# A change to a kernel

A Trainium2 kernel in raw Bass. Each change is traced through the code before it is run; then its result is given, and at the end why.

## The inputs

From the reference program:

~~~python
kernel_name = 'mk_adaln_d1_jaxref_r4_863b99'
~~~

The reference program's inputs, by name, type and shape:

~~~text
L0_attn_x: float32 [8, 1024, 256]
L0_attn_wq: float32 [256, 256]
L0_attn_wk_a: float32 [64, 256]
L0_attn_wk_b: float32 [256, 64]
L0_attn_wv_a: float32 [64, 256]
L0_attn_wv_b: float32 [256, 64]
L0_attn_wo: float32 [256, 256]
L0_ffn_wqkv: float32 [2, 256, 1536]
L0_ffn_q_scale: float32 [2, 64]
L0_ffn_k_scale: float32 [2, 64]
L0_ffn_wo: float32 [2, 512, 256]
L0_ffn_ln_g: float32 [2, 256]
L0_ffn_ln_b: float32 [2, 256]
L0_ffn_w1: float32 [2, 256, 1364]
L0_ffn_b1: float32 [2, 1364]
L0_ffn_w2: float32 [2, 682, 256]
L0_ffn_b2: float32 [2, 256]
L0_c: float32 [8, 256]
L0_wmod: float32 [256, 1536]
~~~

## The kernel

This version passes the check below. Parts that the changes do not touch are left out, as marked.

~~~python
from contextlib import ExitStack
import numpy as np
import concourse.bass as bass
from concourse import mybir
ALU = mybir.AluOpType
ACT = mybir.ActivationFunctionType
AX = mybir.AxisListType
F32 = mybir.dt.float32
BF16 = mybir.dt.bfloat16
F32R = mybir.dt.float32r
I32 = mybir.dt.int32
P = 128
B, N, D = 8, 1024, 256
KT = D // P
NH, HD = 16, 16
LAT = 64
DEPTH, HEADS, DH = 2, 8, 64
WIN = 128
NW = N // WIN
INNER = HEADS * DH
HID = D * 4 * 2 // 3
HB = -(-HID // P)
HL = HID - (HB - 1) * P
QK_SCALE = 8.0
LN_EPS = 1e-5
NORM_FLOOR = 1e-24
CT = 4
CH = CT * P
NC = B * N // CH
MASKED = 3.0e38
# ... lines 31 to 39 left out
RSQRT_INCS = 1 + 3 * RSQRT_STEPS
# ... lines 41 to 44 left out
    def __init__(self, sem, per=1):
        self.sem, self.per, self.k = sem, per, 0
    def upto(self, n, c=None):
        return n * self.per + (self.per if c is None else c)
# ... lines 49 to 65 left out
        self.sems, self.per = sems, per
    def upto(self, n):
        return n // len(self.sems) * self.per + self.per
def constants():
# ... lines 70 to 74 left out
    half = np.arange(0, DH, 2, dtype=f)
# ... lines 76 to 85 left out
    trig = np.concatenate([c * xs * f(-QK_SCALE), c / xs, s * xs * f(-QK_SCALE), s / xs], -1).astype(f)
    trig = trig.reshape(NW, P, 4 * DH)
# ... lines 88 to 90 left out
    mask = np.stack([np.concatenate([prev if w else np.full((P, P), MASKED), own], 1) for w in range(2)])
    return {"ident": ident, "rope": rope, "trig": trig, "mask": mask.astype(f)}
def build(nc, a, out):
    with ExitStack() as ctx:
# ... lines 95 to 100 left out
        x1_d = dram("x1_d", [B, N, D])
        lo_d = [dram(f"lo{s}_d", [B, N, P]) for s in range(2 * DEPTH)]
        hi_d = [dram(f"hi{s}_d", [B, 1 + N, P]) for s in range(2 * DEPTH)]
        trig_d = dram("trig_d", [DEPTH, NW, P, 4 * DH])
        ident = ctx.enter_context(nc.sbuf_tensor("ident", [P, P], F32))
        identb = ctx.enter_context(nc.sbuf_tensor("identb", [P, P], BF16))
        with ExitStack() as first:
            w = {
                "wq": first.enter_context(nc.sbuf_tensor("wqT", [P, KT, D], F32)),
                "wa": first.enter_context(nc.sbuf_tensor("waT", [P, KT, P], F32)),
                "wkb": first.enter_context(nc.sbuf_tensor("wkbT", [P, D], F32)),
                "wvb": first.enter_context(nc.sbuf_tensor("wvbT", [P, D], F32)),
                "wo": first.enter_context(nc.sbuf_tensor("woT", [P, KT, D], F32)),
# ... lines 114 to 128 left out
def rows(x, n):
    flat = x.rearrange("b n c -> (b n) c").rearrange("(q t p) c -> q p t c", p=P, t=CT)
    return flat[bass.ds(n, 1)].rearrange("q p t c -> (q p) t c")
def shifted(x, n, unit):
    per = N // unit
    flat = x[bass.ds(n // per, 1), bass.ds((n % per) * unit, unit), :]
    return flat.rearrange("b (t p) c -> p (b t) c", p=P)
def padded(x, n, unit):
    per = N // unit
    flat = x[bass.ds(n // per, 1), bass.ds((n % per) * unit + 1, unit), :]
    return flat.rearrange("b (t p) c -> p (b t) c", p=P)
def setup(nc, a, ident, identb, w, mod_d, trig_d, hi_d):
    with ExitStack() as ctx:
        def sb(name, shape, dt=F32):
            return ctx.enter_context(nc.sbuf_tensor(name, shape, dt))
        def sem(name):
            return ctx.enter_context(nc.semaphore(name))
# ... lines 146 to 158 left out
        trig = sb("trig_base", [P, NW, 4 * DH])
# ... lines 160 to 163 left out
        loaded, turned, steps, silu, stored = (sem("set_loaded"), sem("set_turned"), sem("set_steps"),
# ... lines 165 to 167 left out
        with nc.Block() as block:
            @block.sync
            def _(sp):
                def load(dst, src):
                    sp.dma_start(dst, src).then_inc(loaded, 16)
                    n_loads[0] += 16
# ... lines 174 to 231 left out
            def _(dve):
# ... lines 233 to 268 left out
                link(nc.vector.tensor_copy(w["wo"][:].rearrange("p k n -> p (k n)"), ps[1][:]))
                link(nc.vector.tensor_copy(w["wa"][:].rearrange("p k n -> p (k n)"), ps[2][:, 0:D]))
# ... lines 271 to 274 left out
                scale, gate = mods[:, 1:6:3, :], mods[:, 2:6:3, :]
# ... lines 276 to 282 left out
def layer_norm_steps(nc, dve, chain, n, steps, x, stats, mv, ve, rstd, tmp):
# ... lines 284 to 298 left out
LN_INCS = 3 + RSQRT_INCS
def projections(nc, x, ident, w, mod_d, parts_d, v_d):
    with ExitStack() as ctx:
        def sb(name, shape, dt=F32):
            return ctx.enter_context(nc.sbuf_tensor(name, shape, dt))
        def sig(name, per=1):
            return Signal(ctx.enter_context(nc.semaphore("pj_" + name)), per)
        def arrivals(name, per, bufs=2):
            return Arrivals([ctx.enter_context(nc.semaphore(f"pj_{name}{p}")) for p in range(bufs)], per)
        R = 4
        xt = sb("pj_x", [P, R, CT, D])
        mrow = sb("pj_mod", [P, R, 2, D])
        stats, mv = sb("pj_stats", [P, CT, 6]), sb("pj_mv", [P, CT, 2])
        ve, rstd, tmp = sb("pj_ve", [P, CT]), sb("pj_rstd", [P, CT]), sb("pj_tmp", [P, CT])
        xn = sb("pj_xn", [P, 2, CT, D])
        hm = sb("pj_hm", [P, 2, CT, D])
# ... lines 315 to 324 left out
        chain = sig("chain", LN_INCS)
        normed = sig("normed")
        modded = sig("modded", 2)
# ... lines 328 to 335 left out
        stored = arrivals("stored", 16 * 7)
# ... lines 337 to 353 left out
        def later(n):
            return not isinstance(n, int) or n >= 2
        def again(n):
            return not isinstance(n, int) or n >= 1
        with nc.Block() as block:
            @block.sync
            def _(sp):
                def load(n, p):
                    if not isinstance(n, int):
                        sp.wait_ge(normed.sem, normed.upto(n - R))
                        sp.wait_ge(modded.sem, modded.upto(n - R))
                    sp.dma_start(xt[:, p], rows(x, n)).then_inc(loaded.sems[p], 16)
                    src = mod_d[bass.ds(n // 2, 1), 0:2, :].to_broadcast([P, 2, D])
                    sp.dma_start(mrow[:, p], src).then_inc(loaded.sems[p], 16)
                def store(n, p):
                    sp.wait_ge(lows.sem, lows.upto(n))
                    for qk in range(2):
                        for part in range(3):
                            dst = parts_d[qk, part].rearrange("(m p) b t -> p m b t", p=P)
                            dst = dst[:, :, bass.ds(n // 2, 1), bass.ds((n % 2) * CH, CH)]
                            sp.dma_start(dst.rearrange("p m b t -> p m (b t)"),
                                         parts[:, p, qk, part]).then_inc(stored.sems[p], 16)
                    sp.wait_ge(v_ready.sem, v_ready.upto(n))
                    sp.dma_start(rows(v_d, n), vs[:, p].rearrange("p t h c -> p t (h c)")).then_inc(stored.sems[p], 16)
# ... lines 378 to 388 left out
            def _(dve):
                nc.vector.memset(vs[:, :, :, :, HD:2 * HD], 1.0).then_inc(ones.sem, 1)
                def stats_of(n, r, steps):
                    if steps[0] == 0:
                        dve.wait_ge(loaded.sems[r], loaded.upto(n))
                    layer_norm_steps(nc, dve, chain, n, steps, xt[:, r], stats, mv, ve[:], rstd[:], tmp[:])
                def normalize(n, r):
                    dve.wait_ge(chain.sem, chain.upto(n))
                    if later(n):
                        dve.wait_ge(modded.sem, modded.upto(n - 2, 1))
                    for t in range(CT):
                        last = nc.vector.tensor_scalar(xn[:, r % 2, t, :], xt[:, r, t, :], mv[:, t, 0:1],
                                                       rstd[:, t:t + 1], ALU.subtract, ALU.mult)
                    last.then_inc(normed.sem, 1)
# ... lines 403 to 450 left out
                def body(n, r, following=True):
                    third(n, r % 2, 0)
                    third(n, r % 2, 1)
                    if following:
                        modulate(n + 2, (r + 2) % R)
# ... lines 456 to 474 left out
                        last = nc.tensor.matmul(pL[:, 0, :], w["wa"][:, k, :], hT[:, p, k, :],
                                                start=(k == 0), stop=(k == KT - 1))
# ... lines 477 to 531 left out
def full_attention(nc, ident, identb, parts_d, v_d, att_d):
# ... lines 533 to 540 left out
    with ExitStack() as ctx:
        def sb(name, shape, dt=F32):
            return ctx.enter_context(nc.sbuf_tensor(name, shape, dt))
        def sem(name):
            return ctx.enter_context(nc.semaphore("fa_" + name))
# ... lines 546 to 570 left out
        stored = Signal(sem("stored"), 16)
# ... lines 572 to 600 left out
        def drive(eng, body):
            body(0, 0)
            with eng.Fori(0, LOOPS) as i:
                for j in range(NB):
                    body(i * NB + 1 + j, (1 + j) % NB)
            for n in range(1 + LOOPS * NB, GROUPS):
                body(n, n % NB)
# ... lines 608 to 611 left out
        with nc.Block() as block:
            @block.sync
            def _(sp):
                def load(n, s):
# ... lines 616 to 634 left out
                def store(n):
                    sp.wait_ge(row_free, divided(n))
                    b, g = n // NG, n % NG
                    dst = att_d[bass.ds(b, 1), :, bass.ds(g * (GH * HD), GH * HD)]
                    sp.dma_start(dst.rearrange("b (k p) c -> p (b k) c", p=P), att[:]).then_inc(stored.sem, 16)
# ... lines 640 to 643 left out
                def body(n, s):
                    if not is_first(n):
                        if not (isinstance(n, int) and n + 2 >= GROUPS):
                            load(n + 2, (s + 2) % NB)
                        store(n - 1)
                    if not is_last(n):
                        max_rows(n + 1, (s + 1) % NB)
# ... lines 651 to 654 left out
            def _(pe):
# ... lines 656 to 716 left out
                def body(n, s):
                    use[0], use[1], use[2] = first_use(n), tile_of(n, s, 0), 0
                    for k in range(KB):
                        rows = step_rows(n, s, k)
# ... lines 721 to 762 left out
            def _(dve):
# ... lines 764 to 811 left out
                def body(n, s):
                    use[0], use[1], use[2] = first_use(n), tile_of(n, s, 0), 0
                    for k in range(KB):
                        rows = step_rows(n, s, k)
# ... lines 816 to 829 left out
def attention_out(nc, x, ident, w, mod_d, att_d, x1_d, lo_dst, hi_dst):
    with ExitStack() as ctx:
        def sb(name, shape, dt=F32):
            return ctx.enter_context(nc.sbuf_tensor(name, shape, dt))
        def sig(name, per=1):
            return Signal(ctx.enter_context(nc.semaphore("ao_" + name)), per)
        def arrivals(name, per, bufs=2):
            return Arrivals([ctx.enter_context(nc.semaphore(f"ao_{name}{p}")) for p in range(bufs)], per)
        R = 4
        at = sb("ao_att", [P, R, CT, D])
# ... lines 840 to 846 stand in the diff
        hm = sb("ao_hm", [P, 2, CT, D])
        pT = ctx.enter_context(nc.psum_tensor("ao_pT", [P, KT, CH], F32))
        pY = ctx.enter_context(nc.psum_tensor("ao_pY", [P, CT, D], F32))
        loaded = arrivals("loaded", 48, R)
        turned, aT_ready, projected = sig("turned"), sig("aT_ready"), sig("projected")
        gated = sig("gated", 2)
# ... lines 853 to 859 stand in the diff
            return not isinstance(n, int) or n >= 1
        def drive(eng, body):
            for n in range(R):
                body(n, n)
            with eng.Fori(1, NC // R) as i:
                for r in range(R):
                    body(i * R + r, r)
        with nc.Block() as block:
            @block.sync
            def _(sp):
                def load(n, p):
                    if not isinstance(n, int):
                        sp.wait_ge(modded.sem, modded.upto(n - R))
                    sp.dma_start(at[:, p], rows(att_d, n)).then_inc(loaded.sems[p], 16)
# ... lines 874 to 895 stand in the diff
                    pe.wait_ge(loaded.sems[r], loaded.upto(n))
# ... lines 897 to 904 left out
                    if again(n):
                        pe.wait_ge(gated.sem, gated.upto(n - 1, 1))
                    for t in range(CT):
                        for k in range(KT):
                            last = nc.tensor.matmul(pY[:, t, :], aT[:, k, t * P:(t + 1) * P], w["wo"][:, k, :],
                                                    start=(k == 0), stop=(k == KT - 1))
                    last.then_inc(projected.sem, 1)
                drive(pe, body)
            @block.scalar
            def _(act):
                def body(n, r):
                    act.wait_ge(turned.sem, turned.upto(n))
                    if again(n):
                        act.wait_ge(projected.sem, projected.upto(n - 1))
                    nc.scalar.copy(aT[:], pT[:]).then_inc(aT_ready.sem, 1)
# ... lines 920 to 945 stand in the diff
                    p = r % 2
                    pool.wait_ge(normed.sem, normed.upto(n))
                    for t_in, t_out, row, op in ((xn, xn, 2, ALU.mult), (xn, hm, 1, ALU.add)):
# ... lines 949 to 955 stand in the diff
                drive(pool, body)
def window_signals(nc, ctx):
    pairs = HEADS // 2
    per = dict(
        x_turned=1, x_high=1, xT_ready=1,
        qk_done=2, v_done=1, v_ready=1,
        squared=2, chain=4, newton=POOL_RSQRT_INCS, scaled=1, rotated=4,
# ... lines 963 to 967 left out
    signals = {name: Signal(ctx.enter_context(nc.semaphore("wa_" + name)), k) for name, k in per.items()}
    for name, bufs, k in (("x_in", WIN_BUFS, 48), ("stored", 2, 32)):
        signals[name] = Arrivals([ctx.enter_context(nc.semaphore(f"wa_{name}{p}")) for p in range(bufs)], k)
    return signals
def window_attention(nc, a, layer, ident, trig_d, src, dst, s):
    TILES = B * NW
    PAIRS = HEADS // 2
    R = WIN_BUFS
# ... lines 976 to 978 left out
    with ExitStack() as ctx:
        def sb(name, shape, dt=F32):
            return ctx.enter_context(nc.sbuf_tensor(f"wa{layer}_{name}", shape, dt))
        def pb(name, shape):
            return ctx.enter_context(nc.psum_tensor(f"wa{layer}_{name}", shape, F32))
        wqkv = sb("wqkv", [P, 2, KT, 3 * INNER], F32R)
        wo = sb("wo", [P, 2, INNER // P, D], F32R)
        wqkv_in = sb("wqkv_in", [P, KT, 3 * INNER])
        wo_in = sb("wo_in", [P, INNER // P, D])
        trig = sb("trig", [P, NW, 4, DH])
        mask = sb("mask", [P, 2, 2 * WIN])
# ... lines 990 to 1009 left out
        gate = sb("gate", [P, PAIRS])
        pQK, pV, pM = pb("pQK", [P, 2, INNER]), pb("pV", [P, INNER]), pb("pM", [P, 512])
        pS, pP, pO = pb("pS", [P, 2, 512]), pb("pP", [P, 512]), pb("pO", [P, PAIRS, P])
# ... lines 1013 to 1019 stand in the diff
        def early(n, k):
            return isinstance(n, int) and n < k
        def within(n):
            return not isinstance(n, int) or 0 <= n < TILES
        def fresh(n, hp):
            return early(n, 1) and layer == 0 and hp < 2
        def drive(eng, body):
            for i in range(NW):
                body(i, i)
            with eng.Fori(1, B) as b:
                for w in range(NW):
                    body(b * NW + w, w)
            for i in range(TILES, TILES + 3):
                body(i, i % NW)
# ... lines 1034 to 1045 stand in the diff
                    sp.dma_start(xs[:, r, 0, :], flat).then_inc(s["x_in"].sems[r], 16)
                    flat = hi_s[bass.ds(b, 1), bass.ds(t * P, P), :].rearrange("b p c -> (b p) c")
                    sp.dma_start(xs[:, r, 1, :], flat).then_inc(s["x_in"].sems[r], 16)
                    flat = hi_s[bass.ds(b, 1), bass.ds(t * P + 1, P), :].rearrange("b p c -> (b p) c")
                    sp.dma_start(xo[:, r, :], flat).then_inc(s["x_in"].sems[r], 16)
                def store(n, p):
                    sp.wait_ge(s["added"].sem, s["added"].upto(g(n)))
                    b, t = n // NW, n % NW
                    flat = lo_t[bass.ds(b, 1), bass.ds(t * P, P), :].rearrange("b p c -> (b p) c")
# ... lines 1055 to 1061 stand in the diff
                        store(i * R + r, r % 2)
                        load(i * R + R + r, r)
                for n in range(TILES - R, TILES):
                    store(n, n % 2)
                sp.wait_ge(s["stored"].sems[0], s["stored"].upto(g(TILES - 2)))
                sp.wait_ge(s["stored"].sems[1], s["stored"].upto(g(TILES - 1)))
            @block.tensor
            def _(pe):
# ... lines 1070 to 1076 left out
                def project(n, j):
                    if j == 2:
# ... lines 1079 to 1084 stand in the diff
                    for i, (k, x, y) in enumerate(products):
                        out = pQK[:, j, :] if j < 2 else pV[:]
                        last = nc.tensor.matmul(out, xT[:, x, k, :], wqkv[:, y, k, j * INNER:(j + 1) * INNER],
# ... lines 1088 to 1092 left out
                def turn_qk(n, j):
# ... lines 1094 to 1102 left out
                    for hp in range(PAIRS):
                        last = nc.tensor.transpose(dst[:, hp * P:(hp + 1) * P],
                                                   qn[:, j, 2 * hp:2 * hp + 2, :].rearrange("p h c -> p (h c)"),
# ... lines 1106 to 1111 stand in the diff
                    if not fresh(n, hp):
                        pe.wait_ge(s["masked"].sem, g(n) * PAIRS + hp - 1)
                    out = pS[:, hp % 2, :].rearrange("p (h w k) -> p h w k", h=2, w=2)
                    for w, kr in enumerate(((r - 1) % R, r % R)):
# ... lines 1116 to 1128 left out
                def values(n, r, hp):
# ... lines 1130 to 1132 left out
                    for w, kr in enumerate(((r - 1) % R, r % R)):
                        for hh in range(2):
                            last = nc.tensor.matmul(pO[hh * DH:(hh + 1) * DH, hp, :], V[:, kr, 2 * hp + hh, :],
# ... lines 1136 to 1149 stand in the diff
                    if within(att):
                        scores(att, r_att, 0)
# ... lines 1152 to 1183 left out
            def _(act):
# ... lines 1185 to 1192 left out
                        act.wait_ge(s["chain"].sem, s["chain"].upto(g(n - 1), j + 1))
# ... lines 1194 to 1224 left out
                def p_out(n, hp):
# ... lines 1226 to 1228 left out
                    nc.scalar.copy(pT[:, hp % 2].rearrange("p h w t -> p (h w t)"),
                                   pP[:]).then_inc(s["pT_ready"].sem, 1)
                def o_out(n):
                    act.wait_ge(s["summed"].sem, s["summed"].upto(g(n)))
                    if not early(n, 1):
                        act.wait_ge(s["projected"].sem, s["projected"].upto(g(n - 1)))
# ... lines 1235 to 1242 stand in the diff
                        x_out(new)
                    if within(end):
# ... lines 1245 to 1268 left out
            def _(pool):
                def weigh(n, p, hp):
# ... lines 1271 to 1273 left out
                    inv = ri[:, p, 2 * hp:2 * hp + 2].unsqueeze(2).to_broadcast([P, 2, 2 * WIN])
                    nc.gpsimd.tensor_tensor(pn[:, hp % 2], pr[:, hp % 2], inv, ALU.mult).then_inc(s["weighted"].sem, 1)
                def newton(n):
                    c = s["newton"]
                    pool.wait_ge(s["chain"].sem, s["chain"].upto(g(n)))
                    for k in range(POOL_RSQRT_INCS):
                        if k > 0:
                            pool.wait_ge(c.sem, c.upto(g(n), k))
# ... lines 1282 to 1287 stand in the diff
                        for hp in range(PAIRS):
                            weigh(i - 2, w % 2, hp)
                    if within(i):
                        newton(i)
                drive(pool, body)
            @block.vector
            def _(dve):
                nc.vector.memset(kT[:], 0.0).then_inc(zeroed, 1)
# ... lines 1296 to 1305 stand in the diff
                        dve.wait_ge(s["exped"].sem, g(n) * PAIRS + hp - 1)
                    nc.vector.memset(gate[:, hp:hp + 1], 0.0)
                    for hh in range(2):
                        h = 2 * hp + hh
                        last = nc.vector.tensor_tensor_reduce(
                            out=sm[:, hp % 2, hh, :], in0=pS[:, hp % 2, hh * 2 * WIN:(hh + 1) * 2 * WIN],
                            in1=mask[:, 0 if w == 0 else 1, :], scale=1.0, scalar=MASKED, op0=ALU.add, op1=ALU.min,
# ... lines 1313 to 1368 left out
                def add(n, r):
                    dve.wait_ge(s["projected"].sem, s["projected"].upto(g(n)))
                    dve.wait_ge(s["x_in"].sems[r], s["x_in"].upto(g(n)))
                    if not early(n, 2):
                        dve.wait_ge(s["stored"].sems[r % 2], s["stored"].upto(g(n - 2)))
                    nc.vector.tensor_tensor(x2[:, r % 2, 0, :], pY[:, 0:P], xs[:, r, 0, :], ALU.add)
                    nc.vector.tensor_tensor(x2[:, r % 2, 1, :], pY[:, P:D], xo[:, r, :],
                                            ALU.add).then_inc(s["added"].sem, 1)
# ... lines 1377 to 1412 left out
def ffn_signals(nc, ctx):
    per = dict(
        chain=LN_INCS, normed=1, biased=2, turned=1, hT_ready=2 * KT, h_split=1,
        gated=HB, lifted=HB, gelu=HB, mixed=HB, u_high=HB, u_split=HB, y_done=1, summed=1, scaled=1, final=1,
# ... lines 1417 to 1421 left out
def feed_forward(nc, a, layer, ident, src, dst, x1_d, mod_d, out, s):
# ... lines 1423 to 1425 left out
    with ExitStack() as ctx:
        def sb(name, shape, dt=F32):
            return ctx.enter_context(nc.sbuf_tensor(f"ff{layer}_{name}", shape, dt))
        w1 = sb("w1", [P, 2, KT, 2, HB * P], F32R)
        w2 = sb("w2", [P, 2, HB, D], F32R)
        w1_in = sb("w1_in", [P, KT, 2, HB * P])
        w2_in = sb("w2_in", [P, HB, D])
        b1 = sb("b1", [P, 2, HB])
        b2 = sb("b2", [P, D])
        lg, lb = sb("lg", [P, KT]), sb("lb", [P, KT])
# ... lines 1436 to 1438 left out
        stats, mv = sb("stats", [P, CT, 6]), sb("mv", [P, CT, 2])
        ve, rstd, tmp = sb("ve", [P, CT]), sb("rstd", [P, CT]), sb("tmp", [P, CT])
# ... lines 1441 to 1447 left out
        if final:
            x1 = sb("x1", [P, 2, CT, D])
# ... lines 1450 to 1452 left out
        pH = ctx.enter_context(nc.psum_tensor(f"ff{layer}_pH", [P, KT, CH], F32))
        pG = ctx.enter_context(nc.psum_tensor(f"ff{layer}_pG", [P, 2, CH], F32))
        pA = ctx.enter_context(nc.psum_tensor(f"ff{layer}_pA", [P, 2, CH], F32))
# ... lines 1456 to 1462 stand in the diff
            return n + base
        def early(n, k):
            return isinstance(n, int) and n < k
        def drive(eng, body):
            for n in range(2):
                body(n, n)
            with eng.Fori(1, NC // 2) as i:
                for p in range(2):
                    body(i * 2 + p, p)
# ... lines 1472 to 1498 stand in the diff
                        sp.wait_ge(s["biased"].sem, s["biased"].upto(g(n - 2)))
                    sp.dma_start(hx[:, p, :, 0:P], rows(lo_s, n)).then_inc(s["x_in"].sems[p], 16)
                    sp.dma_start(hx[:, p, :, P:D], shifted(hi_s, n, CH)).then_inc(s["x_in"].sems[p], 16)
                    sp.dma_start(xo[:, p], padded(hi_s, n, CH)).then_inc(s["x_in"].sems[p], 16)
                def load_last(n, p):
                    if not early(n, 2):
                        sp.wait_ge(s["final"].sem, s["final"].upto(n - 2))
                    sp.dma_start(x1[:, p], rows(x1_d, n)).then_inc(s["last_in"].sems[p], 16)
                    src_ = mod_d[bass.ds(n // 2, 1), 5, :].to_broadcast([P, D])
                    sp.dma_start(gb[:, p, :], src_).then_inc(s["last_in"].sems[p], 16)
                def store(n, p):
                    if final:
                        sp.wait_ge(s["final"].sem, s["final"].upto(n))
                        for half in range(2):
                            sp.dma_start(rows(out, n)[:, 2 * half:2 * half + 2],
                                         yo[:, p, 2 * half:2 * half + 2]).then_inc(s["stored"].sems[p], 16)
                    else:
                        sp.wait_ge(s["summed"].sem, s["summed"].upto(g(n)))
                        sp.dma_start(rows(dst[0], n), y[:, p, :, 0:P]).then_inc(s["stored"].sems[p], 16)
# ... lines 1518 to 1523 stand in the diff
                with sp.Fori(0, NC // 2 - 1) as i:
                    for p in range(2):
                        load(i * 2 + 2 + p, p)
                        store(i * 2 + p, p)
                        if final:
                            load_last(i * 2 + 2 + p, p)
                store(NC - 2, 0)
                store(NC - 1, 1)
                sp.wait_ge(s["stored"].sems[0], s["stored"].upto(g(NC - 2)))
                sp.wait_ge(s["stored"].sems[1], s["stored"].upto(g(NC - 1)))
            @block.vector
            def _(dve):
                nc.vector.memset(w1_in[:, :, :, full:HB * P], 0.0).then_inc(zeroed, 1)
                nc.vector.memset(w2_in[:, HB - 1, :], 0.0).then_inc(zeroed, 1)
                nc.vector.memset(b1[:], 0.0).then_inc(zeroed, 1)
# ... lines 1539 to 1566 left out
                def finish(n, p):
                    dve.wait_ge(s["y_done"].sem, s["y_done"].upto(g(n)))
                    dve.wait_ge(s["biased"].sem, s["biased"].upto(g(n)))
                    if not early(n, 2):
                        if final:
                            dve.wait_ge(s["final"].sem, s["final"].upto(n - 2))
                        else:
                            dve.wait_ge(s["stored"].sems[p], s["stored"].upto(g(n - 2)))
                    nc.vector.tensor_tensor(y[:, p], pY[:], xb[:, p], ALU.add).then_inc(s["summed"].sem, 1)
                NORM_PARTS = (range(0, 1), range(1, 4), range(4, 8), range(8, 12), range(12, LN_INCS + 1))
                def body(n, p, following=True):
                    for j in range(HB):
                        mix(n, j)
                        if following and j < len(NORM_PARTS):
                            norm(n + 1, 1 - p, NORM_PARTS[j])
                    if following:
                        split_h(n + 1, 1 - p)
                    finish(n, p)
# ... lines 1585 to 1593 stand in the diff
                    for p in range(2):
                        body(i * 2 + p, p)
                body(NC - 2, 0)
                body(NC - 1, 1, following=False)
# ... lines 1598 to 1603 stand in the diff
                        pool.wait_ge(s["summed"].sem, s["summed"].upto(g(n - 2)))
                    for half, x in ((0, hx[:, p, :, 0:P]), (1, xo[:, p])):
                        nc.gpsimd.tensor_tensor(xb[:, p, :, half * P:(half + 1) * P], x,
                                                b2[:, half * P:(half + 1) * P].unsqueeze(1).to_broadcast([P, CT, P]),
                                                ALU.add).then_inc(s["biased"].sem, 1)
                    for j in range(HB):
                        pool.wait_ge(s["u_high"].sem, s["u_high"].upto(g(n), j + 1))
                        nc.gpsimd.tensor_tensor(u[:, 1, j, :], uF[:, j % 2, :], u[:, 0, j, :].bitcast(F32),
                                                ALU.subtract).then_inc(s["u_split"].sem, 1)
                    if final:
# ... lines 1614 to 1617 left out
                        nc.gpsimd.tensor_tensor(yg[:], y[:, p], gb[:, p, :].unsqueeze(1).to_broadcast([P, CT, D]),
                                                ALU.mult).then_inc(s["scaled"].sem, 1)
                        pool.wait_ge(s["scaled"].sem, s["scaled"].upto(n))
                        if not early(n, 2):
                            pool.wait_ge(s["stored"].sems[p], s["stored"].upto(g(n - 2)))
# ... lines 1623 to 1625 left out
            def _(pe):
# ... lines 1627 to 1636 left out
                def up(n, p):
                    pe.wait_ge(s["h_split"].sem, s["h_split"].upto(g(n)))
                    for j in range(HB):
                        for half, ps, done, freed in ((1, pG, "gated", "gelu"), (0, pA, "lifted", "mixed")):
                            if not (early(n, 1) and layer == 0 and j < 2):
                                pe.wait_ge(s[freed].sem, g(n) * HB + j - 1)
# ... lines 1643 to 1648 left out
                def down(n, p):
                    if not early(n, 1):
                        pe.wait_ge(s["summed"].sem, s["summed"].upto(g(n - 1)))
                    for j in range(HB):
                        pe.wait_ge(s["u_split"].sem, s["u_split"].upto(g(n), j + 1))
                        for t in range(CT):
                            for i, (x, y) in enumerate(SPLIT_PRODUCTS):
                                last = nc.tensor.matmul(pY[:, t, :], u[:, x, j, t * P:(t + 1) * P], w2[:, y, j, :],
                                                        start=(j == 0 and i == 0 and t % 2 == 0),
# ... lines 1658 to 1664 stand in the diff
                    down(n, n)
                with pe.Fori(0, NC // 2 - 2) as i:
# ... lines 1667 to 1670 left out
                up(NC - 2, 0)
                turn(NC - 1, 1)
                down(NC - 2, 0)
                up(NC - 1, 1)
                down(NC - 1, 1)
# ... lines 1676 to 1683 stand in the diff
                        act.wait_ge(s["h_split"].sem, s["h_split"].upto(g(n - 1)))
                    if not early(n, 2):
                        act.wait_ge(s["lifted"].sem, s["lifted"].upto(g(n - 2)))
                    for k in range(KT):
                        for dst_ in (hF[:, k, :], hT[:, p, 0, k, :]):
                            nc.scalar.activation(dst_, pH[:, k, :], ACT.Identity, bias=lb[:, k:k + 1],
                                                 scale=lg[:, k:k + 1]).then_inc(s["hT_ready"].sem, 1)
                def gelu(n, j):
                    act.wait_ge(s["gated"].sem, s["gated"].upto(g(n), j + 1))
                    if not (early(n, 1) and layer == 0 and j < 2):
                        act.wait_ge(s["mixed"].sem, g(n) * HB + j - 1)
                    nc.scalar.activation(gl[:, j % 2, :], pG[:, j % 2, :], ACT.Gelu,
                                         bias=b1[:, 1, j:j + 1]).then_inc(s["gelu"].sem, 1)
# ... lines 1697 to 1701 left out
                def body(n, p, following=True):
                    gelu(n, 0)
                    for j in range(1, HB):
                        gelu(n, j)
                        u_high(n, j - 1)
                    u_high(n, HB - 1)
                    if following:
                        h_out(n + 1, 1 - p)
# ... lines 1710 to 1735 left out
~~~

## The check

Each version is built for the chip and then run in the instruction-level simulator with its race detector on. The run must end, and the outputs must be finite and agree with the reference within bounds. A version can fail by a data race, a semaphore race, a deadlock, NaN or inf, wrong values, a read of memory that it has not written, or a refusal by the build. The simulator fills memory that was never written with NaN and refuses most reads of bytes that still belong to an earlier tile.

## Change 1, to the kernel above

~~~diff
--- before.py
+++ after.py
@@ -840,7 +840,7 @@
         xt = sb("ao_x", [P, R, CT, D])
         mrow = sb("ao_mod", [P, R, 3, D])
         aT = sb("ao_aT", [P, KT, CH])
-        x1 = sb("ao_x1", [P, 2, CT, D])
+        x1 = sb("ao_x1", [P, R, CT, D])
         stats, mv = sb("ao_stats", [P, CT, 6]), sb("ao_mv", [P, CT, 2])
         ve, rstd, tmp = sb("ao_ve", [P, CT]), sb("ao_rstd", [P, CT]), sb("ao_tmp", [P, CT])
         xn = sb("ao_xn", [P, 2, CT, D])
@@ -853,7 +853,7 @@
         chain = sig("chain", LN_INCS)
         normed = sig("normed")
         modded = sig("modded", 2)
-        stored = arrivals("stored", 48)
+        stored = arrivals("stored", 48, R)
         def later(n):
             return not isinstance(n, int) or n >= 2
         def again(n):
@@ -874,22 +874,22 @@
                     sp.dma_start(xt[:, p], rows(x, n)).then_inc(loaded.sems[p], 16)
                     src = mod_d[bass.ds(n // 2, 1), 2:5, :].to_broadcast([P, 3, D])
                     sp.dma_start(mrow[:, p], src).then_inc(loaded.sems[p], 16)
-                def store(n, p):
+                def store(n, r):
                     sp.wait_ge(gated.sem, gated.upto(n))
-                    sp.dma_start(rows(x1_d, n), x1[:, p]).then_inc(stored.sems[p], 16)
+                    sp.dma_start(rows(x1_d, n), x1[:, r]).then_inc(stored.sems[r], 16)
                     sp.wait_ge(modded.sem, modded.upto(n))
-                    sp.dma_start(rows(lo_dst, n), hm[:, p, :, 0:P]).then_inc(stored.sems[p], 16)
-                    sp.dma_start(padded(hi_dst, n, CH), hm[:, p, :, P:D]).then_inc(stored.sems[p], 16)
+                    sp.dma_start(rows(lo_dst, n), hm[:, r % 2, :, 0:P]).then_inc(stored.sems[r], 16)
+                    sp.dma_start(padded(hi_dst, n, CH), hm[:, r % 2, :, P:D]).then_inc(stored.sems[r], 16)
                 for n in range(R):
                     load(n, n)
                 with sp.Fori(0, NC // R - 1) as i:
                     for r in range(R):
-                        store(i * R + r, r % 2)
+                        store(i * R + r, r)
                         load(i * R + R + r, r)
                 for n in range(NC - R, NC):
-                    store(n, n % 2)
-                sp.wait_ge(stored.sems[0], stored.upto(NC - 2))
-                sp.wait_ge(stored.sems[1], stored.upto(NC - 1))
+                    store(n, n % R)
+                for n in range(NC - R, NC):
+                    sp.wait_ge(stored.sems[n % R], stored.upto(n))
             @block.tensor
             def _(pe):
                 def body(n, r):
@@ -920,26 +920,46 @@
                 drive(act, body)
             @block.vector
             def _(dve):
-                def body(n, r):
-                    p = r % 2
+                def gate(n, r):
                     dve.wait_ge(loaded.sems[r], loaded.upto(n))
                     dve.wait_ge(projected.sem, projected.upto(n))
-                    if later(n):
-                        dve.wait_ge(stored.sems[p], stored.upto(n - 2))
-                    gate = mrow[:, r, 0, :].unsqueeze(1).to_broadcast([P, CT, D])
-                    nc.vector.tensor_tensor(x1[:, p], pY[:], gate, ALU.mult).then_inc(gated.sem, 1)
+                    if not (isinstance(n, int) and n < R):
+                        dve.wait_ge(stored.sems[r], stored.upto(n - R))
+                    row = mrow[:, r, 0, :].unsqueeze(1).to_broadcast([P, CT, D])
+                    nc.vector.tensor_tensor(x1[:, r], pY[:], row, ALU.mult).then_inc(gated.sem, 1)
+                def add(n, r):
                     dve.wait_ge(gated.sem, gated.upto(n, 1))
-                    nc.vector.tensor_tensor(x1[:, p], x1[:, p], xt[:, r], ALU.add).then_inc(gated.sem, 1)
-                    dve.wait_ge(gated.sem, gated.upto(n))
-                    layer_norm_steps(nc, dve, chain, n, range(LN_INCS), x1[:, p], stats, mv, ve[:], rstd[:], tmp[:])
+                    nc.vector.tensor_tensor(x1[:, r], x1[:, r], xt[:, r], ALU.add).then_inc(gated.sem, 1)
+                def stats_of(n, r, steps):
+                    if steps[0] == 0:
+                        dve.wait_ge(gated.sem, gated.upto(n))
+                    layer_norm_steps(nc, dve, chain, n, steps, x1[:, r], stats, mv, ve[:], rstd[:], tmp[:])
+                def normalize(n, r):
                     dve.wait_ge(chain.sem, chain.upto(n))
                     if later(n):
                         dve.wait_ge(modded.sem, modded.upto(n - 2, 1))
                     for t in range(CT):
-                        last = nc.vector.tensor_scalar(xn[:, p, t, :], x1[:, p, t, :], mv[:, t, 0:1],
+                        last = nc.vector.tensor_scalar(xn[:, r % 2, t, :], x1[:, r, t, :], mv[:, t, 0:1],
                                                        rstd[:, t:t + 1], ALU.subtract, ALU.mult)
                     last.then_inc(normed.sem, 1)
-                drive(dve, body)
+                def body(n, r, following=True):
+                    stats_of(n, r, range(0, 6))
+                    if following:
+                        gate(n + 1, (r + 1) % R)
+                    stats_of(n, r, range(6, 8))
+                    if following:
+                        add(n + 1, (r + 1) % R)
+                    stats_of(n, r, range(8, LN_INCS))
+                    normalize(n, r)
+                gate(0, 0)
+                add(0, 0)
+                for n in range(R):
+                    body(n, n)
+                with dve.Fori(1, NC // R - 1) as i:
+                    for r in range(R):
+                        body(i * R + r, r)
+                for n in range(NC - R, NC):
+                    body(n, n % R, following=n + 1 < NC)
             @block.gpsimd
             def _(pool):
                 def body(n, r):
@@ -949,7 +969,7 @@
                         if row == 1:
                             pool.wait_ge(modded.sem, modded.upto(n, 1))
                             if later(n):
-                                pool.wait_ge(stored.sems[p], stored.upto(n - 2))
+                                pool.wait_ge(stored.sems[(r - 2) % R], stored.upto(n - 2))
                         nc.gpsimd.tensor_tensor(t_out[:, p], t_in[:, p],
                                                 mrow[:, r, row, :].unsqueeze(1).to_broadcast([P, CT, D]),
                                                 op).then_inc(modded.sem, 1)
@@ -1013,7 +1033,9 @@
         pX, pY = pM[:, 0:D], pM[:, D:2 * D]
         w_in = ctx.enter_context(nc.semaphore(f"wa{layer}_w_in"))
         zeroed = ctx.enter_context(nc.semaphore(f"wa{layer}_zeroed"))
+        w_high = ctx.enter_context(nc.semaphore(f"wa{layer}_w_high"))
         w_split = ctx.enter_context(nc.semaphore(f"wa{layer}_w_split"))
+        wo_split = ctx.enter_context(nc.semaphore(f"wa{layer}_wo_split"))
         W_LOADS = 4
         def g(n):
             return n + base
@@ -1034,12 +1056,6 @@
         with nc.Block() as block:
             @block.sync
             def _(sp):
-                for dst_, src_ in ((wqkv_in[:], a["L0_ffn_wqkv"][layer].rearrange("(k p) n -> p k n", p=P)),
-                                   (wo_in[:], a["L0_ffn_wo"][layer].rearrange("(k p) n -> p k n", p=P)),
-                                   (trig[:].rearrange("p w a c -> p w (a c)"),
-                                    trig_d[layer].rearrange("w p c -> p w c")),
-                                   (mask[:], a["mask"].rearrange("w p c -> p w c"))):
-                    sp.dma_start(dst_, src_).then_inc(w_in, 16)
                 def load(n, r):
                     b, t = n // NW, n % NW
                     flat = lo_s[bass.ds(b, 1), bass.ds(t * P, P), :].rearrange("b p c -> (b p) c")
@@ -1055,7 +1071,14 @@
                     sp.dma_start(flat, x2[:, p, 0, :]).then_inc(s["stored"].sems[p], 16)
                     flat = hi_t[bass.ds(b, 1), bass.ds(t * P + 1, P), :].rearrange("b p c -> (b p) c")
                     sp.dma_start(flat, x2[:, p, 1, :]).then_inc(s["stored"].sems[p], 16)
-                for n in range(R):
+                load(0, 0)
+                for dst_, src_ in ((wqkv_in[:], a["L0_ffn_wqkv"][layer].rearrange("(k p) n -> p k n", p=P)),
+                                   (wo_in[:], a["L0_ffn_wo"][layer].rearrange("(k p) n -> p k n", p=P)),
+                                   (trig[:].rearrange("p w a c -> p w (a c)"),
+                                    trig_d[layer].rearrange("w p c -> p w c")),
+                                   (mask[:], a["mask"].rearrange("w p c -> p w c"))):
+                    sp.dma_start(dst_, src_).then_inc(w_in, 16)
+                for n in range(1, R):
                     load(n, n)
                 with sp.Fori(0, TILES // R - 1) as i:
                     for r in range(R):
@@ -1079,6 +1102,8 @@
                         pe.wait_ge(s["xT_ready"].sem, s["xT_ready"].upto(g(n)))
                         if not early(n, 2):
                             pe.wait_ge(s["k_ready"].sem, s["k_ready"].upto(g(n - 2)))
+                    if isinstance(n, int) and n == 0:
+                        pe.wait_ge(w_split, (2, 3, 1)[j])
                     if j == 0 and not early(n, 1):
                         pe.wait_ge(s["scaled"].sem, s["scaled"].upto(g(n - 1)))
                     products = [(k, x, y) for k in range(KT) for x, y in SPLIT_PRODUCTS]
@@ -1106,6 +1131,8 @@
                                                    ident[:])
                     last.then_inc(s["q_turned" if j == 0 else "k_turned"].sem, 1)
                 def scores(n, r, hp):
+                    if isinstance(n, int) and n == 0:
+                        pe.wait_ge(zeroed, 2)
                     if hp == 0:
                         pe.wait_ge(s["q_ready"].sem, s["q_ready"].upto(g(n)))
                         pe.wait_ge(s["k_ready"].sem, s["k_ready"].upto(g(n)))
@@ -1136,14 +1163,14 @@
                                                     pT[:, hp % 2, hh, w, :], start=(w == 0), stop=(w == 1))
                     last.then_inc(s["summed"].sem, 1)
                 def project_out(n):
+                    if isinstance(n, int) and n == 0:
+                        pe.wait_ge(wo_split, 1)
                     pe.wait_ge(s["o_ready"].sem, s["o_ready"].upto(g(n)))
                     products = [(hp, x, y) for hp in range(PAIRS) for x, y in SPLIT_PRODUCTS]
                     for i, (hp, x, y) in enumerate(products):
                         last = nc.tensor.matmul(pY, oT[:, x, hp, :], wo[:, y, hp, :],
                                                 start=(i == 0), stop=(i == len(products) - 1))
                     last.then_inc(s["projected"].sem, 1)
-                pe.wait_ge(w_split, 4)
-                pe.wait_ge(zeroed, 2)
                 def body(i, w):
                     new, mid, att, end = i, i - 1, i - 2, i - 3
                     r_att, r_end = w - 2, w - 3
@@ -1235,8 +1262,10 @@
                     nc.scalar.copy(oT[:, 0], pO[:]).then_inc(s["o_high"].sem, 1)
                 act.wait_ge(zeroed, 2)
                 act.wait_ge(w_in, 16 * W_LOADS)
-                nc.scalar.copy(wqkv[:, 0], wqkv_in[:]).then_inc(w_split, 1)
-                nc.scalar.copy(wo[:, 0], wo_in[:]).then_inc(w_split, 1)
+                for j in (2, 0, 1):
+                    cols = slice(j * INNER, (j + 1) * INNER)
+                    nc.scalar.copy(wqkv[:, 0, :, cols], wqkv_in[:, :, cols]).then_inc(w_high, 1)
+                nc.scalar.copy(wo[:, 0], wo_in[:]).then_inc(w_high, 1)
                 def body(i, w):
                     new, mid, att, end = i, i - 1, i - 2, i - 3
                     if within(new):
@@ -1282,6 +1311,9 @@
                         dst_, x, y, op = ((rt, rn, rn, ALU.mult), (rt, rt, ss, ALU.mult),
                                           (rt, three_halves, rt, ALU.subtract), (rn, rn, rt, ALU.mult))[k % 4]
                         nc.gpsimd.tensor_tensor(dst_[:], x[:], y[:], op).then_inc(c.sem, 1)
+                pool.wait_ge(w_in, 16 * W_LOADS)
+                pool.wait_ge(w_high, 4)
+                nc.gpsimd.tensor_tensor(wo[:, 1], wo_in[:], wo[:, 0].bitcast(F32), ALU.subtract).then_inc(wo_split, 1)
                 pool.wait_ge(zeroed, 3)
                 def body(i, w):
                     if within(i - 2):
@@ -1296,10 +1328,11 @@
                 nc.vector.memset(V[:, R - 1], 0.0).then_inc(zeroed, 1)
                 nc.vector.memset(three_halves[:], 1.5).then_inc(zeroed, 1)
                 dve.wait_ge(w_in, 16 * W_LOADS)
-                dve.wait_ge(w_split, 2)
-                nc.vector.tensor_tensor(wqkv[:, 1], wqkv_in[:], wqkv[:, 0].bitcast(F32),
-                                        ALU.subtract).then_inc(w_split, 1)
-                nc.vector.tensor_tensor(wo[:, 1], wo_in[:], wo[:, 0].bitcast(F32), ALU.subtract).then_inc(w_split, 1)
+                for i, j in enumerate((2, 0, 1)):
+                    cols = slice(j * INNER, (j + 1) * INNER)
+                    dve.wait_ge(w_high, i + 1)
+                    nc.vector.tensor_tensor(wqkv[:, 1, :, cols], wqkv_in[:, :, cols],
+                                            wqkv[:, 0, :, cols].bitcast(F32), ALU.subtract).then_inc(w_split, 1)
                 def masks(n, w, hp):
                     dve.wait_ge(s["scored"].sem, s["scored"].upto(g(n), hp + 1))
                     if not fresh(n, hp):
@@ -1456,7 +1489,9 @@
         pY = ctx.enter_context(nc.psum_tensor(f"ff{layer}_pY", [P, CT, D], F32))
         w_in = ctx.enter_context(nc.semaphore(f"ff{layer}_w_in"))
         zeroed = ctx.enter_context(nc.semaphore(f"ff{layer}_zeroed"))
-        w_split = ctx.enter_context(nc.semaphore(f"ff{layer}_w_split"))
+        w_high = ctx.enter_context(nc.semaphore(f"ff{layer}_w_high"))
+        w1_split = ctx.enter_context(nc.semaphore(f"ff{layer}_w1_split"))
+        w2_split = ctx.enter_context(nc.semaphore(f"ff{layer}_w2_split"))
         full = (HB - 1) * P
         LOADS = 11
         def g(n):
@@ -1472,27 +1507,6 @@
         with nc.Block() as block:
             @block.sync
             def _(sp):
-                sp.wait_ge(zeroed, 3)
-                loads = [
-                    (w2_in[:, 0:HB - 1, :], a["L0_ffn_w2"][layer, 0:full].rearrange("(k p) n -> p k n", p=P)),
-                    (w2_in[0:HL, HB - 1, :], a["L0_ffn_w2"][layer, full:HID]),
-                    (b2[:], a["L0_ffn_b2"][layer:layer + 1, :].to_broadcast([P, D])),
-                ]
-                for half in range(2):
-                    loads.append((w1_in[:, :, half, 0:HID],
-                                  a["L0_ffn_w1"][layer, :, half * HID:(half + 1) * HID]
-                                  .rearrange("(k p) n -> p k n", p=P)))
-                for d_, s_ in loads:
-                    sp.dma_start(d_, s_).then_inc(w_in, 16)
-                with nc.allow_non_contiguous_dma(reason="short vectors, once per layer"):
-                    for half in range(2):
-                        row = a["L0_ffn_b1"][layer, half * HID:(half + 1) * HID]
-                        sp.dma_start(b1[:, half, 0:HB - 1],
-                                     row[0:full].rearrange("(k p) -> p k", p=P)).then_inc(w_in, 16)
-                        sp.dma_start(b1[0:HL, half, HB - 1:HB],
-                                     row[full:HID].rearrange("(p k) -> p k", k=1)).then_inc(w_in, 16)
-                    sp.dma_start(lg[:], a["L0_ffn_ln_g"][layer].rearrange("(k p) -> p k", p=P)).then_inc(w_in, 16)
-                    sp.dma_start(lb[:], a["L0_ffn_ln_b"][layer].rearrange("(k p) -> p k", p=P)).then_inc(w_in, 16)
                 def load(n, p):
                     if not early(n, 2):
                         sp.wait_ge(s["normed"].sem, s["normed"].upto(g(n - 2)))
@@ -1518,6 +1532,27 @@
                         sp.dma_start(padded(dst[1], n, CH), y[:, p, :, P:D]).then_inc(s["stored"].sems[p], 16)
                 load(0, 0)
                 load(1, 1)
+                sp.wait_ge(zeroed, 3)
+                loads = [
+                    (w2_in[:, 0:HB - 1, :], a["L0_ffn_w2"][layer, 0:full].rearrange("(k p) n -> p k n", p=P)),
+                    (w2_in[0:HL, HB - 1, :], a["L0_ffn_w2"][layer, full:HID]),
+                    (b2[:], a["L0_ffn_b2"][layer:layer + 1, :].to_broadcast([P, D])),
+                ]
+                for half in range(2):
+                    loads.append((w1_in[:, :, half, 0:HID],
+                                  a["L0_ffn_w1"][layer, :, half * HID:(half + 1) * HID]
+                                  .rearrange("(k p) n -> p k n", p=P)))
+                for d_, s_ in loads:
+                    sp.dma_start(d_, s_).then_inc(w_in, 16)
+                with nc.allow_non_contiguous_dma(reason="short vectors, once per layer"):
+                    for half in range(2):
+                        row = a["L0_ffn_b1"][layer, half * HID:(half + 1) * HID]
+                        sp.dma_start(b1[:, half, 0:HB - 1],
+                                     row[0:full].rearrange("(k p) -> p k", p=P)).then_inc(w_in, 16)
+                        sp.dma_start(b1[0:HL, half, HB - 1:HB],
+                                     row[full:HID].rearrange("(p k) -> p k", k=1)).then_inc(w_in, 16)
+                    sp.dma_start(lg[:], a["L0_ffn_ln_g"][layer].rearrange("(k p) -> p k", p=P)).then_inc(w_in, 16)
+                    sp.dma_start(lb[:], a["L0_ffn_ln_b"][layer].rearrange("(k p) -> p k", p=P)).then_inc(w_in, 16)
                 if final:
                     load_last(0, 0)
                     load_last(1, 1)
@@ -1585,9 +1620,8 @@
                 norm(0, 0, range(LN_INCS + 1))
                 split_h(0, 0)
                 dve.wait_ge(w_in, 16 * LOADS)
-                dve.wait_ge(w_split, 2)
-                nc.vector.tensor_tensor(w1[:, 1], w1_in[:], w1[:, 0].bitcast(F32), ALU.subtract).then_inc(w_split, 1)
-                nc.vector.tensor_tensor(w2[:, 1], w2_in[:], w2[:, 0].bitcast(F32), ALU.subtract).then_inc(w_split, 1)
+                dve.wait_ge(w_high, 2)
+                nc.vector.tensor_tensor(w2[:, 1], w2_in[:], w2[:, 0].bitcast(F32), ALU.subtract).then_inc(w2_split, 1)
                 for n in range(2):
                     body(n, n)
                 with dve.Fori(1, NC // 2 - 1) as i:
@@ -1598,6 +1632,8 @@
             @block.gpsimd
             def _(pool):
                 pool.wait_ge(w_in, 16 * LOADS)
+                pool.wait_ge(w_high, 1)
+                nc.gpsimd.tensor_tensor(w1[:, 1], w1_in[:], w1[:, 0].bitcast(F32), ALU.subtract).then_inc(w1_split, 1)
                 def body(n, p):
                     pool.wait_ge(s["x_in"].sems[p], s["x_in"].upto(g(n)))
                     if not early(n, 2):
@@ -1658,7 +1694,8 @@
                                                         stop=(j == HB - 1 and i == len(SPLIT_PRODUCTS) - 1 and t % 2 == 1))
                     last.then_inc(s["y_done"].sem, 1)
                 turn(0, 0)
-                pe.wait_ge(w_split, 4)
+                pe.wait_ge(w1_split, 1)
+                pe.wait_ge(w2_split, 1)
                 for n in range(2):
                     up(n, n)
                     turn(n + 1, (n + 1) % 2)
@@ -1676,8 +1713,8 @@
             @block.scalar
             def _(act):
                 act.wait_ge(w_in, 16 * LOADS)
-                nc.scalar.copy(w1[:, 0], w1_in[:]).then_inc(w_split, 1)
-                nc.scalar.copy(w2[:, 0], w2_in[:]).then_inc(w_split, 1)
+                nc.scalar.copy(w1[:, 0], w1_in[:]).then_inc(w_high, 1)
+                nc.scalar.copy(w2[:, 0], w2_in[:]).then_inc(w_high, 1)
                 def h_out(n, p):
                     act.wait_ge(s["turned"].sem, s["turned"].upto(g(n)))
                     if not early(n, 1):
~~~

### Trace

1. Hunks in order.
   - attention_out: `x1` goes from 2 to R=4 slots.
   - attention_out: `stored` goes from 2 to 4 semaphores, 48 each.
   - attention_out sync: `store(n, r)` uses `x1[:, r]`, `hm[:, r % 2]`, `stored.sems[r]`; four final waits.
   - attention_out vector: the body is split into `gate`, `add`, `stats_of`, `normalize`; gate and add for n+1 run inside body n; the `stored` wait moves to n-R.
   - attention_out pool: the wait becomes `stored.sems[(r - 2) % R]`.
   - window_attention: new `w_high` and `wo_split`; weight loads come after `load(0, 0)`; PE waits move into `project`, `scores`, `project_out`; ACT copies in three column blocks; pool splits `wo`; DVE splits `wqkv` by block.
   - feed_forward: new `w_high`, `w1_split`, `w2_split`; weight loads come after two x loads; pool splits `w1`, DVE splits `w2`; PE waits on both.

2. Space in attention_out. `x1` grows from 8 to 16 KiB per partition. Named buffers: at 16, xt 16, mrow 12, aT 4, x1 16, xn 8, hm 8, which is 80 KiB plus a few weights, far under about 208 KiB.

3. Counts of `stored`. Each chunk posts three DMAs, 48, on `sems[n % 4]`, and `upto(n)` is `n // 4 * 48 + 48`. NC = 8192/512 = 16. Sync stores 0..11 in the loop (trips 0..2) and 12..15 after it. The last waits are on sems 0..3 for 192 each. Pool at n=2 waits on sems[0] for 48; at n=4, on sems[2] for 48; at n=15, r=3, on sems[1] for (13//4)*48+48 = 192. The counts agree, and each semaphore carries one chunk in flight before `gate` reuses the slot.

4. Could the DVE order deadlock? Body n runs `gate(n + 1)` before `normalize(n)`. Gate n+1 needs `projected` n+1, for which PE needs `gated.upto(n, 1)`, the gate of n, already issued. It needs the load of n+1, which sync issues after `store(n-3)` and after `modded` of n-3. It needs `stored` of n-3. At n=4: chunk 1 only. Nothing there depends on normalize(4), so no cycle appears. Bodies run 0..3, then Fori(1, 3) gives 4..11, then 12..15 with `following` false at 15; `gate` thus runs once for each of 0..15.

5. Order of `gated`. DVE increments: gate 0, add 0, gate 1, add 1, and so on, all from one engine. PE waits 2(n-1)+1 for gate n-1, after which `pY` may be overwritten. `add` waits 2n+1 before reading `x1` in place, and `stats_of` step 0 waits 2n+2. The values match.

6. Does x1's slot hold? `gate(n)` writes `x1[:, r]` after store n-4 has completed. The last other reader, normalize(n-4), is on DVE itself; the 48 that `gate(n)` waits for includes the `hm` stores of n-4, which sync issued after `modded.upto(n-4)`, and pool got there only after `normed` of n-4. `xt` and `mrow` are reloaded only after `modded.upto(n-R)`, which follows normalize, hence add, of that chunk. This slot is covered.

7. What did the removed wait also protect? The old body held `dve.wait_ge(stored.sems[p], stored.upto(n - 2))` before everything else. The 48 for n-2 includes the `hm` stores, which sync issued after `modded.upto(n-2)`, so both pool operations of n-2 had finished. Now the wait in `gate` covers only n-4. Question: is `xn`, still two slots, still protected when `normalize(n)` writes it?

8. Pool lines: `for t_in, t_out, row, op in ((xn, xn, 2, ALU.mult), (xn, hm, 1, ALU.add))`, each incremented by `.then_inc(modded.sem, 1)`. Both operations read `xn[:, p]`; the second reads it to make `hm`. The remaining DVE wait is `dve.wait_ge(modded.sem, modded.upto(n - 2, 1))`. With per=2 that is 2(n-2)+1, satisfied by the multiply of n-2 alone.

9. First trip, n=2, slot 0. Pool chunk 0: multiply raises `modded` to 1; add then reads `xn[:, 0]` and raises it to 2. DVE normalize(2) waits for 1 and writes `xn[:, 0]`. Could another path reach the add of chunk 0? Before normalize(2), DVE has executed gate(3), whose `loaded.sems[3]` comes from the unguarded initial load 3; `projected` 3 needs only loads and gate 2; gate(3) has no `stored` wait, since n < R. The `chain` waits are DVE's own. None involves `modded` at 2.

10. Middle trip, n=6, slot 0. The wait is 2*4+1 = 9. gate(7) waits for `stored.sems[3]` 48, chunk 3, and load 7, which sync issued after `modded.upto(3)` = 8. The add of chunk 4 posts 10. Nothing DVE has waited for reaches 10, so its read of `xn[:, 0]` is unordered with the write. Last, n=15: the wait is 27, while the add of chunk 13 posts 28; with following false there is no gate(16), and gate(15) waited on chunk 11. Unordered there too.

11. Can the add be delayed? It also waits for `stored` of the chunk two earlier, while DVE's waits do not include that event. The chip's engines synchronise only through semaphores, per the Trainium skill's page "Trainium Architecture — The Big Picture"; a likely distance in time is no ordering. If DVE overtakes, the add reads the normalized rows of chunk n instead of the modulated rows of n-2. The accesses are a pool SBUF read and a DVE SBUF write of the same bytes.

12. Does `hm` suffer likewise? Pool writes `hm[:, p]` only after `stored` n-2 on `sems[(r - 2) % R]`, so that stays ordered. `mv` and `rstd`: normalize(n) reads, then the statistics of n+1 write on the same engine; the inner waits of `layer_norm_steps`, which likely order the two, are left out.

13. Window weights. ACT raises `w_high` for blocks 2, 0, 1, then `wo`: values 1..4. DVE waits 1, 2, 3 and raises `w_split` 1..3 in that block order. PE's `(2, 3, 1)[j]` gives j=0→2, j=1→3, j=2→1, each the right block. Pool waits 4 before `wo[:, 1]`, and PE waits `wo_split` 1. ACT waited for `zeroed` 2 before anything, and `scores` at n=0 repeats it. GpSimd touches only SBUF here.

14. Feed-forward. Sync's first loads need no DVE event; `zeroed` comes from DVE's opening memsets; ACT then copies; pool needs 1 (w1), DVE needs 2 (w2); PE waits for both splits. No cycle: DVE's `norm(0, 0)` needs x loads, now issued earlier, and `turn(0, 0)` precedes PE's wait.

15. Weighing: the weight-split hunks close. The `xn` reuse in attention_out does not: moving the `stored` wait to n-R removed the only order between pool's second read of `xn` and DVE's write two chunks later, from n=2 on. The lack of order is present on every schedule, so the race detector is expected to report it first; wrong values would need an actual overtaking. The forecast is a data race.

Verdict before the run: it fails with a data race (chance of passing: 7 in 100).

### Result

The version failed with a data race.

~~~text
RaceCondition: Single-core race (core 0)
WRITE(ao_xn) without proper synchronization with prior op READ(ao_xn) which is Pool instruction #71, but this WRITE is only synchronized with Pool instructions through #70.
Prior Instruction I-10522 :  PL TensorTensor wait:S[ao_modded]>=1 out=[dt.float32@ao_hm_set:[[2048, 128], [1, 1024]]] in=[dt.float32@ao_xn_set:[[2048, 128], [1, 1024]], dt.float32@ao_mod_set+256:[[3072, 128], [0, 4], [1, 256]]] op=AluOpType.add  update:S[ao_modded]++1
Current Instruction I-9893 : DVE TensorScalarPtr wait:S[ao_modded]>=1 out=[dt.float32@ao_xn_set:[[2048, 128], [1, 256]]] in=[dt.float32@ao_x1_set+2048:[[4096, 128], [1, 256]], dt.float32@ao_mv_set:[[8, 128], [1, 1]], dt.float32@ao_rstd_set:[[4, 128], [1, 1]]] op0=AluOpType.subtract reverse0=False op1=AluOpType.mult reverse1=False apply_transpose=False is_tensor_scalar_addr=False is_scalar_tensor_tensor=False is_tensor_tensor_scan=False negate_second_output=False 
~~~

## Trying a fix

Steps 8 and 9 found this fault: the DVE write of `ao_xn` is `normalize(2)`, waiting for `ao_modded` 1; Pool #71 is chunk 0's add, which raises it to 2. The wait must count both Pool reads of chunk n-2.

~~~diff
--- before.py
+++ after.py
@@ -938,5 +938,5 @@
                     dve.wait_ge(chain.sem, chain.upto(n))
                     if later(n):
-                        dve.wait_ge(modded.sem, modded.upto(n - 2, 1))
+                        dve.wait_ge(modded.sem, modded.upto(n - 2))
                     for t in range(CT):
                         last = nc.vector.tensor_scalar(xn[:, r % 2, t, :], x1[:, r, t, :], mv[:, t, 0:1],
~~~

The wait becomes 2(n-2)+2, so both reads of `xn` by chunk n-2 precede the write: 2 at n=2, 28 at n=15. That add needs `normed` n-2 and the store of n-4, neither of which needs `normalize(n)`, so no cycle arises. No buffer or count changes. The remaining risk is a second fault that the first one hid, likely in the moved weight splits, whose printed counts nevertheless agree. Chance of passing: 88 in 100.

The patched version passed the check.

The run confirms that the longer wait orders Pool's add before DVE's write and that no second fault shows, in the simulator; the patched version was not run on a chip. The patch cures the fault and keeps all that the change set out to do. It gives up only the overlap of `normalize(n)` with the add of chunk n-2, which was the race itself. The moved weight splits passed with the rest, not alone.

## Why change 1 failed

A slot may be rewritten only after all its readers, so some wait ahead of the write must cover both Pool operations of chunk n-2.

In the kernel before the change, the DVE body waited `stored.upto(n - 2)` before its first vector instruction. The `hm` stores among them followed `modded.upto(n)` of their chunk, hence the add.

The Trainium skill's page "Trainium Architecture — The Big Picture" says that engines synchronise only through semaphores, so on a chip the add could read chunk n's rows. That harm is not run.

The trace in hindsight. The forecast was right. Steps 7 to 10 decided it: the lost `stored` wait, the threshold 2(n-2)+1, and the first meeting at n=2. Step 10's values at n=6 (9 against 10) and n=15 (27 against 28) recount correctly.

One sentence of step 11 is false: it says that DVE's waits do not include the `stored` event on which the add also waits. The add of chunk n-2 waits for `stored` of n-4, and from n=4 on `gate(n)` waits for the same `stored.upto(n - R)`; at n=2 and n=3 that add has no `stored` wait. The race stands all the same, since no DVE wait covers the add itself. Step 7's "before everything else" is loose: the `loaded` and `projected` waits came first, but no vector instruction did.

Step 12 leaned partly on left-out lines of `layer_norm_steps`, and step 14 on those of `norm` and `turn`. The patched version differs only in the wait, so its pass agrees, in the simulator, with the closing of the `x1`, `stored`, window and feed-forward hunks.

To carry over. When a change loosens a wait for one buffer (here `stored` from n-2 to n-R as `x1` gains slots), list every other buffer that wait ordered, and check for each that the waits that remain, directly or through a chain, still cover every reader of the slot before it is rewritten, not just the first.
